# A change to a kernel

A Trainium2 kernel in raw Bass. Each change is traced through the code before it is run; then its result is given, and at the end why.

## The inputs

The reference program's inputs, by name, type and shape:

~~~text
L0_attn_x: float32 [1, 4096, 256]
L0_attn_Wq: float32 [256, 256]
L0_attn_bq: float32 [256]
L0_attn_Wk: float32 [2, 256, 256]
L0_attn_bk: float32 [2, 256]
L0_attn_Wv: float32 [2, 256, 256]
L0_attn_bv: float32 [2, 256]
L0_attn_Wo: float32 [256, 256]
L0_attn_bo: float32 [256]
L0_attn_ln_g: float32 [256]
L0_attn_ln_b: float32 [256]
L0_ffn_gate_w: float32 [256, 8]
L0_ffn_bias: float32 [8]
L0_ffn_up_w: float32 [8, 256, 1024]
L0_ffn_up_b: float32 [8, 1024]
L0_ffn_down_w: float32 [8, 1024, 256]
L0_ffn_down_b: float32 [8, 256]
L0_ffn_sw_up: float32 [256, 1024]
L0_ffn_sb_up: float32 [1024]
L0_ffn_sw_down: float32 [1024, 256]
L0_ffn_sb_down: float32 [256]
L0_c: float32 [1, 256]
L0_wmod: float32 [256, 1536]
~~~

## The kernel

This version passes the check below. Parts that the changes do not touch are left out, as marked.

~~~python
from contextlib import ExitStack
import concourse.bass as bass
from concourse import mybir
ALU = mybir.AluOpType
ACT = mybir.ActivationFunctionType
F32 = mybir.dt.float32
F32R = mybir.dt.float32r
BF16 = mybir.dt.bfloat16
U32 = mybir.dt.uint32
I32 = mybir.dt.int32
AX = mybir.AxisListType
P = 128
N, C = 4096, 256
NT = N // P
TG = 4
NG = NT // TG
CK = C // P
HEADS, D = 16, 16
KV = 2
E, TOPK = 8, 2
INNER = 4 * C
MK = INNER // P
# ... lines 23 to 30 left out
EPS_LN, EPS = 1e-5, 1e-6
HALF = 512
SRAW = 229312 - 2 * CK * INNER * 4
class Map:
    def __init__(self, nc, start):
        self.nc, self.at = nc, start
    def __call__(self, name, shape, dtype):
        size = 1
        for n in shape[1:]:
            size *= n
        size *= mybir.dt.size(dtype)
        t = self.nc.alloc_sbuf_tensor_at(name, shape, dtype, offset=self.at)
        self.at += -(-size // 64) * 64
        return t
def adaln_block(nc, x, Wq, bq, Wk, bk, Wv, bv, Wo, bo, ln_g, ln_b, gate_w, gate_b, up_w, up_b,
# ... lines 46 to 48 left out
    sem = lambda name: ctx.enter_context(nc.semaphore(name))
# ... lines 50 to 54 left out
    zero_v = sx[:, C:2 * C].rearrange("(p t) c -> p t c", t=NT)
    waited = sem("waited")
    def wait(eng, semaphore, value):
# ... lines 58 to 81 stand in the diff
    one_f = keep("one_f", [P, P], F32)
    x_at = keep.at
# ... lines 84 to 96 left out
    expo = keep("expo", [P, 2, 128], F32)
# ... lines 98 to 115 left out
    heads = att("heads", [P, P // D], F32)
    tri = att("tri", [P, P], BF16)
    one_b = att("one_b", [P, P], BF16)
    q_at = att.at
    qT = att("qT", [P, CK, NT * P], F32)
    after_q = att.at
    p1w = Map(nc, after_q)
    wkq = p1w("wkq", [P, 2, CK, (KV + 1) * C], F32R)
    wv = p1w("wv", [P, CK, KV * C], F32)
    bk_row = p1w("bk_row", [P, KV * C], F32)
    bv_row = p1w("bv_row", [P, KV * C], F32)
    bq_col = p1w("bq_col", [P, CK], F32)
    blocks = p1w("blocks", [P, P], F32)
# ... lines 129 to 134 stand in the diff
    ks_at = b1.at
    ks = b1("ks", [P, TG, KV * C], F32)
    ksq = b1("ksq", [P, 2, KV * C], F32)
    kn = b1("kn", [P, TG, KV * C], F32)
    kss = b1("kss", [P, TG, KV * HEADS], F32)
    kinv = b1("kinv", [P, TG, KV * HEADS], F32)
    ktmp = b1("ktmp", [P, TG, KV * HEADS], F32)
    bn0 = b1("bn0", [P, NT, 6], F32)
    lnb_rows = b1("lnb_rows", [P, CK, P], F32)
    lng_col = b1("lng_col", [P, CK], F32)
    lnb_col = b1("lnb_col", [P, CK], F32)
    gw_raw = b1("gw_raw", [P, CK, E], F32)
    ub_raw = b1("ub_raw", [E * MK, P], F32)
    bo_s = b1("bo_s", [P, C], F32)
    hole = [Map(nc, q_at + (k * NT * P + NT * P // 2) * 4) for k in range(CK)]
    mw_a = hole[0]("mw_a", [P, CK, 2 * C], F32)
    eye2 = hole[0]("eye2", [P, CK, C], F32)
    c_rows = hole[0]("c_rows", [P, CK, P], F32)
# ... lines 153 to 158 stand in the diff
    rowm = early("rowm", [P, 4, C], F32)
    gate_t = early("gate_t", [P, 2, 2, C], F32)
    woA = early("woA", [P, CK, C], F32)
    assert early.at <= wo_at
    bsum = Map(nc, wo_at + CK * C * 4)("bsum", [P, KV * C], F32)
    c_col = b1("c_col", [P, CK], F32)
    c_act = b1("c_act", [P, CK], F32)
    s_col = b1("s_col", [P, CK], F32)
    sa_col = b1("sa_col", [P, CK], F32)
    sa_rows = b1("sa_rows", [P, CK, P], F32)
    assert b1.at <= SRAW, (b1.at, SRAW)
    N_ROW = 9
    ld_c, ld_ma, ld_mb, ld_b, ld_row, ld_sh, ld_v = [sem(n) for n in (
        "ld_c", "ld_ma", "ld_mb", "ld_b", "ld_row", "ld_sh", "ld_v")]
    ld_w = [sem(f"ld_w{i}") for i in range(3)]
    x_in = [sem(f"x_in{g}") for g in range(5)]
    x_of = (0, 1, 2, 3, 3, 4, 4, 4)
    (consts, c_silu, c_spread, mod_mm, mod_ok, wt_mm, wa_ok, w_hi1, w_lo1, kb_mm, kb_ok, qb_mm, qb_ok, pool0,
     x_stat, x_mv, rs_ok, v_mm, v_raw, v_eye, v_done, vb_mm, vb_cp, row_mm, row_cp, wo_mm, wo_cp, wo_ga, wo_ln, wo_hi,
     bo_mm, bo_cp, ub_mm, ub_cp, lnb_ok) = [sem(n) for n in (
# ... lines 179 to 181 left out
        "lnb_ok")]
    names = ("xn_one", "xn_ok", "tp1", "hi1", "lo1", "k_mm", "k_ev", "k_silu", "k_sq", "k_red",
# ... lines 184 to 189 stand in the diff
    Gs = s1("Gs", [P, 4, C + 1], F32)
    sts = s1("sts", [P, 4, P], F32)
    GT = Map(nc, kraw_at)("GT", [P, 4, CK, P], F32)
    with ExitStack() as mem, nc.Block() as block:
        psG = mem.enter_context(nc.psum_tensor("psG", [P, 4, HALF], F32))
        psR = mem.enter_context(nc.psum_tensor("psR", [P, 2, HALF], F32))
        psT = mem.enter_context(nc.psum_tensor("psT", [P, 2, HALF], F32))
        @block.sync
        def _(sp):
# ... lines 199 to 221 left out
            ):
                sp.dma_start(dst, src).then_inc(ld_row, 16)
# ... lines 224 to 226 left out
            sp.wait_ge(v_done, 2 * KV + 1)
# ... lines 228 to 231 left out
        def _(pool):
            step = [0]
            def link(ins):
                step[0] += 1
                ins.then_inc(pool0, 1)
                pool.wait_ge(pool0, step[0])
            def rstd(g):
                at = slice(TG * g, TG * g + TG)
# ... lines 240 to 243 left out
                nc.gpsimd.tensor_tensor(rs1[:, 3, at], rs1[:, 2, at], rs1[:, 1, at], ALU.mult).then_inc(rs_ok, 1)
# ... lines 245 to 248 left out
            for k in range(CK):
                ins = nc.gpsimd.affine_select(out=eye2[:, k], in_=eye2[:, k], compare_op=ALU.not_equal, fill=1.0,
# ... lines 251 to 253 left out
            nc.gpsimd.memset(expo[:, 1], -0.5).then_inc(consts, 1)
# ... lines 255 to 311 left out
            def split(n):
                a, k, h = n // 4, n // 2 % 2, n % 2
                at = slice(h * INNER // 2, (h + 1) * INNER // 2)
                src = sraw[:, a, k, at]
                w = (su[:, :, k, at],
                     sd[:, :, k * MK // 2:(k + 1) * MK // 2].rearrange("p b m n -> p b (m n)")[:, :, at])[a]
                nc.gpsimd.tensor_copy(w[:, 0], src).then_inc(sw_hi, 1)
                pool.wait_ge(sw_hi, n + 1)
                nc.gpsimd.tensor_tensor(w[:, 1], src, f32(w[:, 0]), ALU.subtract).then_inc(sw_lo, 1)
# ... lines 321 to 323 left out
            pool.wait_ge(v_done, 2 * KV + 1)
# ... lines 325 to 329 left out
        def _(act):
# ... lines 331 to 342 left out
            def high(g, k):
                act.wait_ge(tp1, 2 * g + k + 1)
                nc.scalar.copy(hT[:, g % 2, 0, k], psT[:, k]).then_inc(hi1, 1)
# ... lines 346 to 362 left out
            def key(g, t):
# ... lines 364 to 370 left out
                nc.scalar.activation(ksq[:, t % 2], ks[:, t], ACT.Square, bias=expo[:, 0, 0:1]).then_inc(k_sq, 1)
            def query(g, o):
                act.wait_ge(q_mm, CK * g + o + 1)
                nc.scalar.activation(qT[:, o, HALF * g:HALF * g + HALF], psR[:, o], ACT.Silu,
                                     bias=bq_col[:, o:o + 1]).then_inc(q_silu, 1)
# ... lines 376 to 380 left out
            def values():
                for i in range(KV):
                    act.wait_ge(v_mm, i + 1)
                    nc.scalar.copy(wA[:, 3 + i].rearrange("p k n -> p (k n)"), psG[:, 1 + i]).then_inc(v_raw, 1)
# ... lines 385 to 390 left out
            def output():
                act.wait_ge(wo_mm, 1)
                nc.scalar.copy(woA[:].rearrange("p k n -> p (k n)"), psG[:, 0]).then_inc(wo_cp, 1)
                act.wait_ge(vb_mm, 1)
                nc.scalar.copy(bsum[:], psG[:, 1]).then_inc(vb_cp, 1)
                act.wait_ge(ub_mm, 1)
                nc.scalar.copy(ubias[:], psG[:, 2, 0:E * MK]).then_inc(ub_cp, 1)
                act.wait_ge(bo_mm, 1)
                nc.scalar.copy(bo_s[:], psG[:, 3, 0:C]).then_inc(bo_cp, 1)
            def project():
                act.wait_ge(wo_ga, 1)
                for k in range(CK):
# ... lines 403 to 411 stand in the diff
                if g + 1 < NG:
                    high(g + 1, 0)
# ... lines 414 to 421 left out
                    output()
                query(g, 1)
# ... lines 424 to 434 stand in the diff
            pe.wait_ge(c_silu, 1)
            pe.wait_ge(ld_ma, 16)
# ... lines 437 to 441 left out
            def weight(i, bank):
                for k in range(CK):
                    for o in range(CK):
                        mm = nc.tensor.transpose(psG[:, bank, k * C + o * P:k * C + (o + 1) * P],
                                                 wnat[:, i, o, k * P:(k + 1) * P], ident[:])
                return mm
            def turn(g, k):
                pe.wait_ge(xn_ok, TG * g + TG)
                if g:
                    pe.wait_ge(lo1, 2 * g - 1 + k)
# ... lines 452 to 474 left out
            def keys(g, t):
                if t == 0:
                    pe.wait_ge(lo1, 2 * g + 2)
# ... lines 478 to 483 left out
                elif g:
                    pe.wait_ge(q_silu, CK * (g - 1) + t + 1)
# ... lines 486 to 492 left out
            def queries(g, o):
                pe.wait_ge(k_ev, TG * g + 3 + o)
                if g == 0:
                    pe.wait_ge(w_lo1, 3 * CK)
                n = 0
                for k in range(CK):
                    for a, b in ((0, 0), (0, 1), (1, 0)):
                        col = KV * C + o * P
                        mm = nc.tensor.matmul(psR[:, o], wkq[:, b, k, col:col + P], hT[:, g % 2, a, k],
                                              start=(n == 0), stop=(n == 3 * CK - 1))
                        n += 1
                mm.then_inc(q_mm, 1)
# ... lines 505 to 524 left out
            def output():
# ... lines 526 to 529 left out
                nc.tensor.transpose(psG[:, 2, 0:E * MK], ub_raw[:], ident[0:E * MK, 0:E * MK]).then_inc(ub_mm, 1)
# ... lines 531 to 542 left out
            for g in range(NG):
# ... lines 544 to 556 left out
                if g + 1 < NG:
# ... lines 558 to 565 left out
                queries(g, 0)
                if g == 0:
                    output()
# ... lines 569 to 583 stand in the diff
            for j in range(4):
                kv, hf = j // 2, j % 2
                for k in range(CK):
                    at = kv * C + hf * P
# ... lines 588 to 593 stand in the diff
                dve.wait_ge(x_in[x_of[g]], 16 * x_of.count(x_of[g]))
                for n in range(TG * g, TG * g + TG):
# ... lines 596 to 605 left out
            def rest(i):
                col = (0, C, KV * C)[i]
# ... lines 608 to 614 left out
            nc.vector.tensor_copy(c_rows[:], c_act[:].unsqueeze(2).broadcast_to([P, CK, P])).then_inc(c_spread, 1)
# ... lines 616 to 621 left out
            nc.vector.tensor_copy(sa_rows[:], psG[:, 0, 0:CK].unsqueeze(2).broadcast_to([P, CK, P])).then_inc(mod_ok, 1)
# ... lines 623 to 625 left out
            def low(g, k):
                dve.wait_ge(hi1, 2 * g + k + 1)
                nc.vector.tensor_tensor(hT[:, g % 2, 1, k], psT[:, k], f32(hT[:, g % 2, 0, k]), ALU.subtract
                                        ).then_inc(lo1, 1)
# ... lines 630 to 634 left out
            nc.vector.tensor_tensor(bk_row[:], psR[:, 1], bk_row[:], ALU.add).then_inc(kb_ok, 1)
# ... lines 636 to 645 left out
            flat = lambda t: t[:].rearrange("p t h -> p (t h)")
            def body(g, more):
                def evac(t):
# ... lines 649 to 651 left out
                    nc.vector.tensor_tensor(kraw[:, t % 2], psR[:, t % 2], bk_row[:], ALU.add).then_inc(k_ev, 1)
# ... lines 653 to 657 left out
                def link(ins):
                    n[0] += 1
                    ins.then_inc(k_inv, 1)
                    dve.wait_ge(k_inv, INVERSE * g + n[0])
# ... lines 662 to 688 left out
                inverse_norm(link, flat(kinv), flat(kss), flat(ktmp))
                assert n[0] == INVERSE
                if g + 3 < NG:
                    statistics(g + 3)
            for g in range(NG):
# ... lines 694 to 699 stand in the diff
            dve.wait_ge(g_tp, 1)
            nc.vector.tensor_copy(GT[:, 0:2].rearrange("p j k n -> p (j k n)"), psT[:, 0]).then_inc(g_tc, 1)
            dve.wait_ge(s_mm, 1)
            dve.wait_ge(g_cp, 4)
            dve.wait_ge(v_done, 2 * KV + 1)
            for j in range(4):
                kv, hf = j // 2, j % 2
                nc.vector.scalar_tensor_tensor(sts[:, j], bv_row[:, kv * C + hf * P:kv * C + hf * P + P],
                                               Gs[:, j, C:C + 1], psR[:, 0, j * P:(j + 1) * P],
                                               ALU.mult, ALU.add).then_inc(s_dve, 1)
            dve.wait_ge(s_dve, 4)
            for hf in range(CK):
                nc.vector.scalar_tensor_tensor(sts[:, hf], sts[:, hf], float(N) ** -KV, sts[:, 2 + hf],
                                               ALU.mult, ALU.mult).then_inc(s_dve, 1)
# ... lines 714 to 723 stand in the diff
    rs2 = b2("rs2", [P, 2, 2, TG], F32)
    zT = b2("zT", [P, 2, CK, HALF], F32R)
    z2 = b2("z2", [P, TG, C], F32)
    lgT = z2[0:E, 0:HALF // C].rearrange("e a c -> e (a c)")
    h2 = b2("h2", [P, 2, TG, ROW], F32)
    h2T = b2("h2T", [P, 2, 2, CK, HALF], F32R)
    gf = b2("gf", [P, 2, HALF], F32)
    ghi = b2("ghi", [P, 3, HALF], F32R)
    glo = b2("glo", [P, 3, HALF], F32R)
# ... lines 733 to 769 left out
    W = CK * INNER
# ... lines 771 to 774 left out
    tb_c, tb_d, tb_pool, tab_ok, pad_st, db_in, up_in, dn_in, w_hi, w_ok = [sem(n) for n in (
# ... lines 776 to 780 left out
    def weights(sp, e):
        sp.dma_start(raw_up[:], up_v[bass.ds(e, 1)].rearrange("a p k n -> p (a k) n")).then_inc(up_in, 16)
        sp.dma_start(raw_dn[:], down_v[bass.ds(e, 1)].rearrange("a p k n -> p (a k) n")).then_inc(dn_in, 16)
    def split_hi(act, n, s, which=(0, 1)):
        for i in which:
            wait(act, (up_in, dn_in)[i], 16 * n + 16)
            src = (raw_up, raw_dn)[i][:].rearrange("p k n -> p (k n)")
            dst = (wup, wdn)[i][s][:, 0].rearrange("p k n -> p (k n)")
            for h in range(2):
                at = slice(h * W // 2, (h + 1) * W // 2)
                nc.scalar.copy(dst[:, at], src[:, at]).then_inc(w_hi, 1)
    def split_lo(dve, n, s, which=(0, 1)):
        for i in which:
            src = (raw_up, raw_dn)[i][:].rearrange("p k n -> p (k n)")
            hi, lo = [(wup, wdn)[i][s][:, a].rearrange("p k n -> p (k n)") for a in range(2)]
            for h in range(2):
                at = slice(h * W // 2, (h + 1) * W // 2)
# ... lines 798 to 808 stand in the diff
        body(0, 0, True, False)
        body(1, 1, True, True)
        body(2, 0, True, True)
        with eng.Fori(1, NG // 2 - 1) as i:
            body(2 * i + 1, 1, True, True)
            body(2 * i + 2, 0, True, True)
        body(NG - 1, 1, True, True)
        body(NG, 0, False, True)
    PASSES = ((0, 0), (0, 1), (1, 0))
    with ExitStack() as mem, nc.Block() as block:
        psU = mem.enter_context(nc.psum_tensor("psU", [P, 2, HALF], F32))
        psY = mem.enter_context(nc.psum_tensor("psY", [P, 2, HALF], F32))
# ... lines 821 to 842 stand in the diff
                        for k in range(CK):
                            at = (t % 2) * C + k * P
                            mm = nc.tensor.matmul(psO[:, at:at + P], q5[:, k, t * P:(t + 1) * P], state[:, k],
                                                  start=True, stop=True)
                    mm.then_inc(o_mm, 1)
                def turn_z(k):
                    pe.wait_ge(zo_ok, TG * g + TG)
                    if later(g, 1):
                        pe.wait_ge(th_lo, 2 * g - 1 + k)
                    for t in range(TG):
                        mm = nc.tensor.transpose(psZ[:, k, t * P:(t + 1) * P], oz[:, t, k * P:(k + 1) * P], ident[:])
                    mm.then_inc(tz_mm, 1)
                def attend(h):
                    pe.wait_ge(x_ev, 2 * g + 1) if h else pe.wait_ge(o_ev, 2 * g + 2)
# ... lines 857 to 867 left out
                def turn_h(k):
                    pe.wait_ge(h2_ok, TG * g + TG)
                    pe.wait_ge(tz_lo, 2 * g + 1 + k)
                    for t in range(TG):
                        mm = nc.tensor.transpose(psZ[:, k, t * P:(t + 1) * P], h2[:, q, t, k * P:(k + 1) * P], ident[:])
                    mm.then_inc(th_mm, 1)
                def gate():
                    pe.wait_ge(th_lo, 2 * f + 2)
                    if later(f, 1):
# ... lines 877 to 881 left out
                                                  start=(n == 0), stop=(n == 5))
                            n += 1
# ... lines 884 to 891 stand in the diff
                    mm.then_inc(gt_mm, 1)
                def rank():
                    pe.wait_ge(rt_oh, f + 1)
                    nc.tensor.matmul(psM[:, RANK:RANK + TG * E], tri[:], ohb[:].rearrange("p t e -> p (t e)"),
                                     start=True, stop=False, skip_group_check=True)
                    for t in range(TG - 1):
                        n = TG - 1 - t
                        nc.tensor.matmul(psM[:, RANK + (t + 1) * E:RANK + TG * E].rearrange("p (t e) -> p t e", e=E),
                                         one_b[:], ohb[:, t:t + 1].broadcast_to([P, n, E]), start=False,
                                         stop=(t == TG - 2), skip_group_check=True)
                    for t in range(TG):
                        mm = nc.tensor.matmul(psM[:, TOTAL:TOTAL + E], one_b[:], ohb[:, t], start=(t == 0),
# ... lines 904 to 917 left out
                def down(m):
                    pe.wait_ge(u_lo, MK * f + m + 1)
                    if m == 0 and later(f, 1):
# ... lines 921 to 928 left out
                def chunk(m):
                    if ffn_on:
                        if m < MK:
# ... lines 932 to 939 stand in the diff
                if att_on:
                    outs(0)
                if ffn_on:
                    turn_gate()
# ... lines 944 to 949 stand in the diff
                    up(4)
                if att_on:
# ... lines 952 to 955 left out
                if not att_on:
                    rank()
                if att_on:
                    attend(0)
                chunk(5)
                if att_on:
                    attend(1)
                if ffn_on and att_on:
# ... lines 964 to 966 left out
                if att_on:
                    turn_h(0)
                    turn_h(1)
            staggered(pe, body)
        @block.scalar
# ... lines 972 to 983 stand in the diff
                def gelu(m):
                    act.wait_ge(u_mm, MK * f + m + 1)
                    if later(f, 1) or m >= 2:
                        act.wait_ge(u_lo, MK * f + m - 1)
                    nc.scalar.activation(gf[:, m % 2], psU[:, m % 2], ACT.Gelu, bias=sbu[:, m:m + 1]).then_inc(u_g, 1)
                    act.wait_ge(u_g, MK * f + m + 1)
                    if later(f, 1) or m >= 3:
                        act.wait_ge(d_mm, MK * f + m - 2)
                    nc.scalar.copy(ghi[:, m % 3], gf[:, m % 2]).then_inc(u_hi, 1)
# ... lines 993 to 1000 stand in the diff
                        gelu(m)
                if att_on:
                    high(tz_mm, tz_hi, zT, 0)
                    high(tz_mm, tz_hi, zT, 1)
# ... lines 1005 to 1007 left out
                if att_on:
                    if not (isinstance(g, int) and g == NG - 1):
                        g2 = g + 1
# ... lines 1011 to 1017 stand in the diff
            split_hi(act, 0, 0)
            act.wait_ge(sh_ev, 2 * NG)
            act.dma_start(shd_v[:, TG * (NG - 1):NT, :], sh[:]).then_inc(sh_st, 16)
        @block.vector
        def _(dve):
            def body(g, q, att_on, ffn_on):
                f, r = g - 1, 1 - q
# ... lines 1025 to 1048 stand in the diff
                    wait(dve, o_ev, 2 * g + h + 1)
                    for t in (2 * h, 2 * h + 1):
                        nc.vector.bn_stats(bn2[:, 0, t], oz[:, t]).then_inc(self2, 1)
                    for t in (2 * h, 2 * h + 1):
                        wait(dve, self2, 8 * g + t + 1)
                        nc.vector.bn_aggr(mv2[:, 0, t], bn2[:, 0, t]).then_inc(stat2, 1)
                def out_norm():
                    dve.wait_ge(rstd2, 2 * g + 1)
                    for t in range(TG):
                        nc.vector.tensor_scalar(oz[:, t], oz[:, t], mv2[:, 0, t, 0:1], rs2[:, 0, 1, t:t + 1],
                                                ALU.subtract, ALU.mult).then_inc(zo_ok, 1)
                def low_z(k):
                    dve.wait_ge(tz_hi, 2 * g + k + 1)
                    nc.vector.tensor_tensor(zT[:, 1, k], psZ[:, k], f32(zT[:, 0, k]), ALU.subtract).then_inc(tz_lo, 1)
                def x_read(h):
# ... lines 1064 to 1070 left out
                    for t in (2 * h, 2 * h + 1):
                        wait(dve, self2, 8 * g + TG + t + 1)
                        nc.vector.bn_aggr(mv2[:, 1, t], bn2[:, 1, t]).then_inc(stat2, 1)
                def x_mean():
                    if later(g, 1):
                        dve.wait_ge(h2_ok, TG * g)
                    for t in range(TG):
                        wait(dve, stat2, 8 * g + TG + t + 1)
                        nc.vector.scalar_tensor_tensor(z2[:, t], tile(t), mv2[:, 1, t, 0:1], scale_b[:],
                                                       ALU.subtract, ALU.mult).then_inc(z2_ok, 1)
                def x_norm():
                    dve.wait_ge(rstd2, 2 * g + 2)
# ... lines 1083 to 1100 left out
                def step(ins):
                    n[0] += 1
                    ins.then_inc(rt_dve, 1)
                    wait(dve, rt_dve, ROUTE * f + n[0])
# ... lines 1105 to 1119 left out
                def choose():
# ... lines 1121 to 1133 left out
                    for k in range(TOPK):
                        last = nc.vector.tensor_tensor(wd[:, k], oh[:, k], wt[:, :, k:k + 1].broadcast_to([P, TG, E]),
# ... lines 1136 to 1140 left out
                def place():
# ... lines 1142 to 1153 left out
                    assert n[0] == ROUTE
                    nc.vector.sem_inc(pos_ok, 1)
                def shared_read():
                    dve.wait_ge(d_mm, MK * f + MK)
                    if later(f, 1):
                        dve.wait_ge(sh_st, 16 * f)
                    for h in range(2):
                        nc.vector.scalar_tensor_tensor(sh[:, 2 * h:2 * h + 2],
                                                       psY[:, h].rearrange("p (t c) -> p t c", c=C), 0.1,
# ... lines 1163 to 1171 stand in the diff
                    out_read(0)
                if ffn_on:
                    gate_read()
                low_g(0)
                if att_on:
# ... lines 1177 to 1180 left out
                if att_on:
                    out_norm()
                low_g(2)
# ... lines 1184 to 1194 stand in the diff
                    x_mean()
                if tail:
                    place()
                    dve.wait_ge(rt_dve, ROUTE * NG)
                    table_experts()
                low_g(5)
# ... lines 1201 to 1206 stand in the diff
                if tail:
                    table_slots()
# ... lines 1209 to 1211 left out
                if tail:
                    split_lo(dve, 0, 0)
# ... lines 1214 to 1219 stand in the diff
                ins.then_inc(tb_d, 1)
                dve.wait_ge(tb_d, tn[0])
            per_tile = lambda a: a.unsqueeze(1).broadcast_to([P, ETL, a.shape[-1]])
            def table_experts():
# ... lines 1224 to 1226 left out
                link(nc.vector.tensor_tensor(tcmp, run[:].unsqueeze(2).broadcast_to([P, E, NT // 2]), io_k[:], ALU.is_gt))
                link(nc.vector.tensor_reduce(ntl[:], tcmp, AX.X, ALU.add))
                link(nc.vector.tensor_tensor(tsel[:], upto[:], ntl[:].unsqueeze(1).broadcast_to([P, E, E]), ALU.mult))
                link(nc.vector.tensor_reduce(tend[:], tsel[:], AX.X, ALU.add))
                link(nc.vector.tensor_tensor(gecm[:], io_t[:].unsqueeze(2).broadcast_to([P, ETL, E]), per_tile(tend[:]),
# ... lines 1232 to 1265 left out
            pf_ok = sem("pf_ok")
            staggered(dve, body)
        @block.gpsimd
        def _(pool):
            def body(g, q, att_on, ffn_on):
                f, r = g - 1, 1 - q
                def rstd(i):
                    wait(pool, stat2, 8 * g + TG * (i + 1))
                    nc.gpsimd.tensor_scalar(rs2[:, i, 0], mv2[:, i, :, 1], EPS_LN, None, ALU.add).then_inc(rse2, 1)
                    wait(pool, rse2, 2 * g + i + 1)
                    nc.gpsimd.tensor_tensor(rs2[:, i, 1], rs2[:, i, 0], expo[:, 1, 0:TG], ALU.pow).then_inc(rstd2, 1)
                def bias(g):
# ... lines 1278 to 1298 left out
            def link(ins):
                n[0] += 1
                ins.then_inc(tb_pool, 1)
                wait(pool, tb_pool, n[0])
# ... lines 1303 to 1314 left out
        def _(sp):
# ... lines 1316 to 1319 left out
            for f in range(NG - 1):
                sp.wait_ge(sh_ev, 2 * f + 2)
                sp.dma_start(shd_v[:, bass.ds(TG * f, TG), :], sh[:]).then_inc(sh_st, 16)
                sp.wait_ge(x_ev, 2 * f + 2)
                sp.dma_start(xr_v[:, bass.ds(TG * f, TG), :], X[:, bass.ds(TG * f, TG), :]).then_inc(x_st, 16)
# ... lines 1325 to 1328 left out
            for e in range(E):
                row = entry(sp, padt, e, E * REG - TR)
                sp.dma_start(hs[bass.ds(row, TR), :].rearrange("(h p) c -> p h c", p=P),
                              prow[:].unsqueeze(1).broadcast_to([P, 2, ROW])).then_inc(pad_st, 16)
            sp.wait_ge(x_ev, 2 * NG)
            sp.dma_start(xr_v[:, TG * (NG - 1):NT, :], X[:, TG * (NG - 1):NT, :]).then_inc(x_st, 16)
            sp.wait_ge(sh_st, 16 * NG)
            sp.wait_ge(x_st, 16 * NG)
            sp.wait_ge(zero_st, 16 * NG)
# ... lines 1338 to 1361 left out
    (ht_mm, ht_hi, ht_lo, eu_mm, eu_g, eu_hi, eu_lo, ey_mm, ey_ev, y_ok, s_ok, b_ok, ix_c, ix_ok, io_ok, f_c, f_s,
     ) = [sem(n) for n in names]
    h_in = [sem(f"h_in{i}") for i in range(2)]
    g_in = [sem(f"g_in{i}") for i in range(2)]
    w_st = [sem(f"w_st{i}") for i in range(2)]
    o_st = [sem(f"o_st{i}") for i in range(2)]
    m_in = [sem(f"m_in{i}") for i in range(2)]
    MC = MK // 2
    def tiles(eng, body, last=None):
# ... lines 1371 to 1392 left out
    with ExitStack() as mem, nc.Block() as block:
# ... lines 1394 to 1397 left out
        def _(sp):
# ... lines 1399 to 1426 left out
            sp.wait_ge(scat, 16 * TG * TOPK * NG)
# ... lines 1428 to 1495 left out
        def _(act):
# ... lines 1497 to 1505 left out
            def high(j, u):
                act.wait_ge(ht_mm, j + 1)
                nc.scalar.copy(eT[:, u, 0].rearrange("p k n -> p (k n)"), psH[:]).then_inc(ht_hi, 1)
            def chunk(j, u, e, c):
# ... lines 1510 to 1512 left out
                for m in range(2):
                    nc.scalar.activation(gu[:, c % 2, m], psU[:, c, m * TR:(m + 1) * TR], ACT.Gelu,
                                         bias=ubias[:, bass.ds(e * MK + 2 * c + m, 1)]).then_inc(eu_g, 1)
# ... lines 1516 to 1518 left out
                nc.scalar.copy(gTh[:, u, 2 * c:2 * c + 2], gu[:, c % 2]).then_inc(eu_hi, 1)
# ... lines 1520 to 1552 left out
        def _(dve):
# ... lines 1554 to 1568 left out
            def targets(j, u, i):
# ... lines 1570 to 1574 left out
                nc.vector.tensor_scalar(own[:], iota_h[:], rowf[:, bass.ds(j, 1)], None, ALU.add).then_inc(ix_c, 1)
# ... lines 1576 to 1578 left out
                nc.vector.scalar_tensor_tensor(widx[:, u], sec[:], float(BIG), half, ALU.mult, ALU.add).then_inc(ix_ok, 1)
                nc.vector.scalar_tensor_tensor(oidx[:, u], sec[:], -float(BIG), tok, ALU.mult, ALU.add).then_inc(ix_ok, 1)
            def result(j, u, e):
# ... lines 1582 to 1584 left out
                nc.vector.tensor_tensor(yc[:], psE[:, u].rearrange("p (h c) -> p h c", c=C),
                                        dbias[:, bass.ds(e, 1), :].broadcast_to([P, 2, C]), ALU.add).then_inc(ey_ev, 1)
# ... lines 1587 to 1598 left out
            def largest(j):
# ... lines 1600 to 1602 left out
                nc.vector.tensor_scalar(top[:, 0], top[:, 0], EPS, None, ALU.add).then_inc(f_c, 1)
                wait(dve, f_c, 3 * j + 2)
                nc.vector.reciprocal(top[:, 1], top[:, 0]).then_inc(f_c, 1)
# ... lines 1606 to 1657 left out
        def _(pool):
# ... lines 1659 to 1668 left out
            def body(j, u, more, i):
# ... lines 1670 to 1672 left out
                for h in range(2):
                    first = bass.IndirectOffsetOnAxis(ap=widx[:, u, h:h + 1], axis=0)
# ... lines 1675 to 1715 left out
~~~

## The check

Each version is built for the chip and then run in the instruction-level simulator with its race detector on. The run must end, and the outputs must be finite and agree with the reference within bounds. A version can fail by a data race, a semaphore race, a deadlock, NaN or inf, wrong values, a read of memory that it has not written, or a refusal by the build. The simulator fills memory that was never written with NaN and refuses most reads of bytes that still belong to an earlier tile.

## Change 1, to the kernel above

~~~diff
--- before.py
+++ after.py
@@ -58,24 +58,19 @@
         eng.wait_ge(semaphore, value)
         if not isinstance(value, int):
             eng.sem_inc(waited, 1)
-    def rsqrt(link, y, x, t, between=lambda n: None):
+    def inverse_guess(link, y, x, t):
         link(nc.vector.tensor_scalar(t.bitcast(I32), x.bitcast(I32), 1, None, ALU.logical_shift_right))
         link(nc.vector.tensor_scalar(y.bitcast(I32), t.bitcast(I32), -1.0, float(0x5F3759DF), ALU.mult, ALU.add))
+    def inverse_step(link, y, x, t, n):
+        link(nc.vector.tensor_tensor(t, y, y, ALU.mult))
+        link(nc.vector.scalar_tensor_tensor(t, x, -0.5, t, ALU.mult, ALU.mult))
+        if n == 2:
+            link(nc.vector.scalar_tensor_tensor(t, y, -EPS, t, ALU.mult, ALU.add))
+        link(nc.vector.scalar_tensor_tensor(y, t, 1.5, y, ALU.add, ALU.mult))
+    def inverse_norm(link, y, x, t):
+        inverse_guess(link, y, x, t)
         for n in range(3):
-            between(n)
-            link(nc.vector.tensor_tensor(t, y, y, ALU.mult))
-            link(nc.vector.scalar_tensor_tensor(t, x, -0.5, t, ALU.mult, ALU.mult))
-            link(nc.vector.scalar_tensor_tensor(y, t, 1.5, y, ALU.add, ALU.mult))
-    RSQRT = 11
-    def inverse_norm(link, y, x, t):
-        link(nc.vector.tensor_scalar(t.bitcast(I32), x.bitcast(I32), 1, None, ALU.logical_shift_right))
-        link(nc.vector.tensor_scalar(y.bitcast(I32), t.bitcast(I32), -1.0, float(0x5F3759DF), ALU.mult, ALU.add))
-        for n in range(3):
-            link(nc.vector.tensor_tensor(t, y, y, ALU.mult))
-            link(nc.vector.scalar_tensor_tensor(t, x, -0.5, t, ALU.mult, ALU.mult))
-            if n == 2:
-                link(nc.vector.scalar_tensor_tensor(t, y, -EPS, t, ALU.mult, ALU.add))
-            link(nc.vector.scalar_tensor_tensor(y, t, 1.5, y, ALU.add, ALU.mult))
+            inverse_step(link, y, x, t, n)
     INVERSE = 12
     keep = Map(nc, -(-nc.sbuf_base // 64) * 64)
     ident = keep("ident", [P, P], F32)
@@ -129,6 +124,7 @@
     b1 = Map(nc, p1w.at)
     XR = 3
     xn = b1("xn", [P, XR, TG, C + 1], F32)
+    hT_at = b1.at
     hT = b1("hT", [P, 2, 2, CK, HALF], F32R)
     kraw_at = b1.at
     kraw = b1("kraw", [P, 2, KV * C], F32)
@@ -153,6 +149,14 @@
     mw_b = hole[1]("mw_b", [P, CK, 4 * C], F32)
     assert hole[0].at <= q_at + NT * P * 4 and hole[1].at <= q_at + 2 * NT * P * 4
     sraw = Map(nc, SRAW)("sraw", [P, 2, CK, INNER], F32)
+    sq_a = Map(nc, SRAW)("sq_a", [P, TG, CK, HALF], F32)
+    sq_b = Map(nc, hT_at)("sq_b", [P, 3, CK, HALF], F32)
+    square_of = lambda g: sq_b[:, g - 1] if 1 <= g <= 3 else sq_a[:, (g + 3) % TG if g == 0 else g - TG]
+    b2 = Map(nc, after_q)
+    q5 = b2("q5", [P, CK, HALF], F32)
+    nq = b2("nq", [P, 3, NG * TG * HEADS], F32)
+    NQ = TG * HEADS
+    assert b2.at <= after_q + 2 * CK * (KV + 1) * C * 4
     early = Map(nc, phase)
     wnat = early("wnat", [P, 2 * KV + 2, CK, C], F32)
     wA = early("wA", [P, 2 * KV + 1, CK, C], F32)
@@ -184,6 +188,7 @@
              "k_inv", "k_n", "g_mm", "q_mm", "q_silu", "sw_hi", "sw_lo")
     (xn_one, xn_ok, tp1, hi1, lo1, k_mm, k_ev, k_silu, k_sq, k_red, k_inv, k_n, g_mm, q_mm, q_silu,
      sw_hi, sw_lo) = [sem(n) for n in names]
+    sq_ok, q_pre, nm_mm, nm_ev, rq_ok = [sem(n) for n in ("sq_ok", "q_pre", "nm_mm", "nm_ev", "rq_ok")]
     later = lambda g, n: not isinstance(g, int) or g >= n
     g_cp, g_tp, g_tc, s_mm, s_dve = [sem(n) for n in ("g_cp", "g_tp", "g_tc", "s_mm", "s_dve")]
     s1 = Map(nc, ks_at)
@@ -403,9 +408,16 @@
                     nc.scalar.activation(woA[:, k], woA[:, k], ACT.Copy, scale=lng_col[:, k:k + 1]).then_inc(wo_ln, 1)
                 act.wait_ge(wo_ln, CK)
                 nc.scalar.copy(wo[:, 0], woA[:]).then_inc(wo_hi, 1)
+            def square(g):
+                act.wait_ge(q_silu, CK * g + CK)
+                nc.scalar.activation(square_of(g), qT[:, :, HALF * g:HALF * g + HALF], ACT.Square, bias=expo[:, 0, 0:1]
+                                     ).then_inc(sq_ok, 1)
             for g in range(NG):
                 key(g, 0)
                 key(g, 1)
+                if g == NG - 1:
+                    act.wait_ge(sw_lo, 8)
+                    square(0)
                 if g == 0:
                     rows()
                     values()
@@ -424,11 +436,19 @@
                 if g + 2 < NG:
                     for t in range(TG):
                         normal(g + 2, t)
+            act.wait_ge(q_mm, CK * NG)
+            nc.scalar.activation(q5[:], qT[:, :, 0:HALF], ACT.Identity, bias=expo[:, 0, 0:1]).then_inc(q_pre, 1)
+            for g in (1, 2, 3):
+                square(g)
             for j in (2, 3):
                 act.wait_ge(g_mm, TG * NG)
                 nc.scalar.copy(Gs[:, j], psG[:, j, 0:C + 1]).then_inc(g_cp, 1)
             act.wait_ge(g_tp, 2)
-            nc.scalar.copy(GT[:, 2:4].rearrange("p j k n -> p (j k n)"), psT[:, 1]).then_inc(g_tc, 1)
+            nc.scalar.copy(GT[:, 2:4].rearrange("p j k n -> p (j k n)"), psR[:, 1]).then_inc(g_tc, 1)
+            for g in range(TG, NG):
+                if g == NG - 1:
+                    act.wait_ge(nm_mm, 1)
+                square(g)
         @block.tensor
         def _(pe):
             pe.wait_ge(xn_one, 1)
@@ -569,15 +589,30 @@
                 if g:
                     sums(g - 1, 3)
                 queries(g, 1)
+            def norms(g, tiles):
+                pe.wait_ge(sq_ok, g + 1)
+                for t in tiles:
+                    for k in range(CK):
+                        at = g * NQ + t * HEADS + k * (P // D)
+                        mm = nc.tensor.matmul(psT[:, 1, at:at + P // D], square_of(g)[:, k, t * P:(t + 1) * P], heads[:],
+                                              start=True, stop=True)
+                if tiles[-1] == TG - 1:
+                    mm.then_inc(nm_mm, 1)
+            pe.wait_ge(lo1, 2 * NG)
+            norms(0, (0, 1, 2, 3))
             for t in range(TG):
                 sums(NG - 1, t)
+            norms(1, (0, 1))
+            pe.wait_ge(q_silu, CK * NG)
             for j in range(4):
                 pe.wait_ge(g_cp, 4)
                 for k in range(CK):
                     at = (j % 2) * C + k * P
-                    mm = nc.tensor.transpose(psT[:, j // 2, at:at + P], Gs[:, j, k * P:(k + 1) * P], ident[:])
+                    mm = nc.tensor.transpose((psT[:, 0], psR[:, 1])[j // 2][:, at:at + P], Gs[:, j, k * P:(k + 1) * P],
+                                             ident[:])
                 if j % 2:
                     mm.then_inc(g_tp, 1)
+            norms(1, (2, 3))
             pe.wait_ge(g_tc, 2)
             pe.wait_ge(v_done, 2 * KV + 1)
             pe.wait_ge(q_silu, CK * NG - 1)
@@ -588,6 +623,8 @@
                     mm = nc.tensor.matmul(psR[:, 0, j * P:(j + 1) * P], GT[:, j, k], wv[:, k, at:at + P],
                                           start=(k == 0), stop=(k == CK - 1))
             mm.then_inc(s_mm, 1)
+            norms(2, (0, 1, 2, 3))
+            norms(3, (0, 1, 2, 3))
         @block.vector
         def _(dve):
             def statistics(g):
@@ -694,6 +731,16 @@
                 body(g, g + 1 < NG)
             for t in range(TG):
                 unit(NG - 1, t)
+            nn = [0]
+            def chain(ins):
+                nn[0] += 1
+                ins.then_inc(rq_ok, 1)
+                dve.wait_ge(rq_ok, nn[0])
+            dve.wait_ge(nm_mm, 1)
+            nc.vector.tensor_copy(nq[:, 0, 0:NQ], psT[:, 1, 0:NQ]).then_inc(nm_ev, 1)
+            dve.wait_ge(nm_ev, 1)
+            inverse_norm(chain, nq[:, 1, 0:NQ], nq[:, 0, 0:NQ], nq[:, 2, 0:NQ])
+            assert nn[0] == INVERSE
             dve.wait_ge(g_mm, TG * NG)
             for j in (0, 1):
                 nc.vector.tensor_copy(Gs[:, j], psG[:, j, 0:C + 1]).then_inc(g_cp, 1)
@@ -714,10 +761,6 @@
             dve.wait_ge(s_dve, 6)
             for hf in range(CK):
                 nc.vector.tensor_tensor(state[:, hf], sts[:, hf], blocks[:], ALU.mult)
-    b2 = Map(nc, after_q)
-    q5 = b2("q5", [P, CK, HALF], F32)
-    qsq = b2("qsq", [P, CK, HALF], F32)
-    nq = b2("nq", [P, 4, TG * HEADS], F32)
     oz = b2("oz", [P, TG, C], F32)
     bn2 = b2("bn2", [P, 2, TG, 6], F32)
     mv2 = b2("mv2", [P, 2, TG, 2], F32)
@@ -798,11 +841,11 @@
                 dve.wait_ge(w_hi, 4 * n + 2 * i + h + 1)
                 ins = nc.vector.tensor_tensor(lo[:, at], src[:, at], f32(hi[:, at]), ALU.subtract)
             ins.then_inc(w_ok, 1)
-    names = ("q_pre", "nm_mm", "nm_ev", "rq_ok", "o_mm", "o_ev", "stat2", "self2", "rse2",
+    names = ("o_mm", "o_ev", "stat2", "self2", "rse2",
              "rstd2", "zo_ok", "tz_mm", "tz_hi", "tz_lo", "xb_ok", "a_mm", "x_ev", "z2_ok", "h2_set", "h2_ok",
              "th_mm", "th_hi", "th_lo", "gt_row", "gt_cp", "gt_mm", "gt_ev", "gt_sc", "rt_dve", "rt_oh", "rt_mm", "pos_ok",
              "scat", "u_mm", "u_g", "u_hi", "u_lo", "d_mm", "sh_ev", "sh_st", "x_st", "zero_st")
-    (q_pre, nm_mm, nm_ev, rq_ok, o_mm, o_ev, stat2, self2, rse2, rstd2, zo_ok, tz_mm, tz_hi,
+    (o_mm, o_ev, stat2, self2, rse2, rstd2, zo_ok, tz_mm, tz_hi,
      tz_lo, xb_ok, a_mm, x_ev, z2_ok, h2_set, h2_ok, th_mm, th_hi, th_lo, gt_row, gt_cp, gt_mm, gt_ev, gt_sc, rt_dve, rt_oh,
      rt_mm, pos_ok, scat, u_mm, u_g, u_hi, u_lo, d_mm, sh_ev, sh_st, x_st, zero_st) = [sem(n) for n in names]
     def staggered(eng, body):
@@ -821,22 +864,22 @@
         psZ = mem.enter_context(nc.psum_tensor("psZ", [P, 2, HALF], F32))
         psO = mem.enter_context(nc.psum_tensor("psO", [P, HALF], F32))
         psM = mem.enter_context(nc.psum_tensor("psM", [P, HALF], F32))
-        NORM, GATE, RANK, TOTAL = 0, 64, 96, 128
+        GATE, RANK, TOTAL = 64, 96, 128
         @block.tensor
         def _(pe):
             def body(g, q, att_on, ffn_on):
                 f, r = g - 1, 1 - q
-                def norms():
-                    pe.wait_ge(q_pre, 2 * g + 2)
-                    if later(g, 2):
-                        pe.wait_ge(rt_dve, 20 * g - 20)
+                def norms(n):
+                    pe.wait_ge(sq_ok, n + 1)
                     for t in range(TG):
                         for k in range(CK):
-                            at = NORM + t * HEADS + k * (P // D)
-                            mm = nc.tensor.matmul(psM[:, at:at + P // D], qsq[:, k, t * P:(t + 1) * P], heads[:],
+                            at = n * NQ + t * HEADS + k * (P // D)
+                            mm = nc.tensor.matmul(psM[:, at:at + P // D], square_of(n)[:, k, t * P:(t + 1) * P], heads[:],
                                                   start=True, stop=True)
                     mm.then_inc(nm_mm, 1)
                 def outs(h):
+                    if not h:
+                        pe.wait_ge(q_pre, g + 1)
                     if later(g, 1) or h:
                         pe.wait_ge(o_ev, 2 * g + 1) if h else pe.wait_ge(x_ev, 2 * g)
                     for t in (2 * h, 2 * h + 1):
@@ -884,8 +927,8 @@
                     mm.then_inc(gt_row, 1)
                 def turn_gate():
                     wait(pe, gt_cp, f + 1)
-                    if att_on:
-                        wait(pe, nm_ev, g + 1)
+                    if isinstance(f, int) and f == 0:
+                        pe.wait_ge(nm_ev, 2)
                     for t in range(TG):
                         mm = nc.tensor.transpose(psM[:, GATE + t * E:GATE + (t + 1) * E],
                                                  lgT[:, t * P:(t + 1) * P], ident[0:E, 0:E])
@@ -932,8 +975,6 @@
                             up(m)
                         if m >= 2:
                             down(m - 2)
-                if att_on:
-                    norms()
                 if ffn_on:
                     gate()
                 chunk(0)
@@ -944,6 +985,9 @@
                 chunk(1)
                 if att_on:
                     outs(1)
+                if isinstance(g, int) and g == 0:
+                    for n in range(TG, NG):
+                        norms(n)
                 chunk(2)
                 chunk(3)
                 if ffn_on:
@@ -972,12 +1016,6 @@
         def _(act):
             def body(g, q, att_on, ffn_on):
                 f, r = g - 1, 1 - q
-                def queries():
-                    if later(g, 1):
-                        act.wait_ge(o_mm, 2 * g)
-                    src = qT[:, :, bass.ds(HALF * g, HALF)]
-                    nc.scalar.activation(q5[:], src, ACT.Identity, bias=expo[:, 0, 0:1]).then_inc(q_pre, 1)
-                    nc.scalar.activation(qsq[:], src, ACT.Square, bias=expo[:, 0, 0:1]).then_inc(q_pre, 1)
                 def high(mm, out, dst, k):
                     act.wait_ge(mm, 2 * g + k + 1)
                     nc.scalar.copy(dst[:, 0, k], psZ[:, k]).then_inc(out, 1)
@@ -993,8 +1031,6 @@
                 def score():
                     act.wait_ge(gt_ev, f + 1)
                     nc.scalar.activation(sc[:], lg[:], ACT.Sigmoid).then_inc(gt_sc, 1)
-                if att_on and isinstance(g, int) and g == 0:
-                    queries()
                 if ffn_on:
                     score()
                     for m in range(4):
@@ -1011,7 +1047,6 @@
                         act.wait_ge(o_mm, 2 * g2)
                         src = qT[:, :, bass.ds(HALF * g2, HALF)]
                         nc.scalar.activation(q5[:], src, ACT.Identity, bias=expo[:, 0, 0:1]).then_inc(q_pre, 1)
-                        nc.scalar.activation(qsq[:], src, ACT.Square, bias=expo[:, 0, 0:1]).then_inc(q_pre, 1)
                     high(th_mm, th_hi, h2T[:, q], 0)
                     high(th_mm, th_hi, h2T[:, q], 1)
             staggered(act, body)
@@ -1025,24 +1060,16 @@
                 def tile(t):
                     return X[:, bass.ds(TG * g + t, 1), :].rearrange("p a c -> p (a c)")
                 def norm_read():
-                    dve.wait_ge(nm_mm, g + 1)
-                    nc.vector.tensor_copy(nq[:, 0], psM[:, NORM:NORM + TG * HEADS]).then_inc(nm_ev, 1)
-                def norm_inverse():
-                    n = [0]
-                    STEPS = RSQRT + 3
-                    def link(ins):
-                        n[0] += 1
-                        ins.then_inc(rq_ok, 1)
-                        dve.wait_ge(rq_ok, STEPS * g + n[0])
-                    dve.wait_ge(nm_ev, g + 1)
-                    rsqrt(link, nq[:, 2], nq[:, 0], nq[:, 3])
-                    link(nc.vector.tensor_scalar(nq[:, 0], nq[:, 2], EPS, 1.0, ALU.mult, ALU.add))
-                    link(nc.vector.reciprocal(nq[:, 3], nq[:, 0]))
-                    link(nc.vector.tensor_tensor(nq[:, 1], nq[:, 2], nq[:, 3], ALU.mult))
-                    assert n[0] == STEPS
+                    dve.wait_ge(nm_mm, NG)
+                    nc.vector.tensor_copy(nq[:, 0, NQ:], psM[:, NQ:]).then_inc(nm_ev, 1)
+                    dve.wait_ge(nm_ev, 2)
+                    inverse_guess(chain, nq[:, 1, NQ:], nq[:, 0, NQ:], nq[:, 2, NQ:])
+                def norm_step(n):
+                    inverse_step(chain, nq[:, 1, NQ:], nq[:, 0, NQ:], nq[:, 2, NQ:], n)
+                first = isinstance(g, int) and g == 0
                 def out_read(h):
                     dve.wait_ge(o_mm, 2 * g + h + 1)
-                    inv = nq[:, 1, 2 * h * HEADS:(2 * h + 2) * HEADS].unsqueeze(2).broadcast_to([P, 2 * HEADS, D])
+                    inv = nq[:, 1, bass.ds(NQ * g + 2 * h * HEADS, 2 * HEADS)].unsqueeze(2).broadcast_to([P, 2 * HEADS, D])
                     nc.vector.tensor_tensor(oz[:, 2 * h:2 * h + 2].rearrange("p t (h d) -> p (t h) d", d=D),
                                             psO[:].rearrange("p (h d) -> p h d", d=D), inv, ALU.mult
                                             ).then_inc(o_ev, 1)
@@ -1163,9 +1190,6 @@
                                                        sbd_row[:].unsqueeze(1).broadcast_to([P, 2, C]),
                                                        ALU.mult, ALU.add).then_inc(sh_ev, 1)
                 tail = not att_on
-                if att_on:
-                    norm_read()
-                    norm_inverse()
                 if ffn_on:
                     gate_copy()
                 if att_on:
@@ -1184,11 +1208,16 @@
                 if att_on:
                     low_z(0)
                     low_z(1)
+                if first:
+                    norm_read()
+                    norm_step(0)
                 low_g(3)
                 if ffn_on:
                     choose()
                 if att_on:
                     x_read(0)
+                if first:
+                    norm_step(1)
                 low_g(4)
                 if att_on:
                     x_read(1)
@@ -1201,6 +1230,8 @@
                 low_g(6)
                 if att_on:
                     x_norm()
+                if first:
+                    norm_step(2)
                 low_g(7)
                 if ffn_on and not tail:
                     place()
@@ -1214,6 +1245,11 @@
                 if att_on:
                     low_h(0)
                     low_h(1)
+            nn = [INVERSE]
+            def chain(ins):
+                nn[0] += 1
+                ins.then_inc(rq_ok, 1)
+                dve.wait_ge(rq_ok, nn[0])
             tn = [0]
             def link(ins):
                 tn[0] += 1
~~~

### Trace

1. Hunks in order.
- H1: `rsqrt` and `RSQRT` go; `inverse_norm` splits into `inverse_guess` and `inverse_step`.
- H2: `hT_at` recorded.
- H3: new `sq_a` (on `sraw`), `sq_b` (from `hT_at`), `square_of`; `b2`, `q5` and a larger `nq` move up.
- H4: `sq_ok, q_pre, nm_mm, nm_ev, rq_ok` created in block 1.
- H5: ScalarE `square(g)`; `square(0)` at g=7 after `sw_lo` 8.
- H6: ScalarE writes `q5`, squares 1-3, reads `psR[:, 1]` into `GT`, squares 4-7.
- H7: TensorE `norms` into `psT[:, 1]`; transposes j=2,3 go to `psR[:, 1]`.
- H8: `norms(2)`, `norms(3)` after `s_mm`.
- H9: VectorE copies `psT[:, 1, 0:NQ]` to `nq` and inverts it.
- H10, H11: old `b2` head, `qsq` and semaphore names removed.
- H12: block-2 `norms(n)` into `psM`; `outs(0)` waits `q_pre`.
- H13: `turn_gate` waits `nm_ev` 2 at f=0.
- H14, H15: per-group `norms()` removed; `norms(4..7)` at g=0.
- H16-H18: block-2 `queries()` and the `qsq` square removed.
- H19-H23: `norm_read` copies `psM[:, NQ:]`; `norm_step`; `out_read` index; `chain`.

2. Counts. `inverse_guess` links 2, the steps 3+3+4, total 12 = `INVERSE`. Block 2's `chain` starts at 12 and adds 12 at g=0, which lies outside the `Fori`. Consistent.

3. `square_of`: g=0 gives `sq_a[:, 3]`; 1..3 give `sq_b[:, 0..2]`; 4..7 give `sq_a[:, 0..3]`. Groups 0 and 7 share slot 3. `square(7)` waits `nm_mm` 1, raised by the last matmul of `norms(0)`. The Trainium skill, page "TensorE: Matmul & The Clock Gate", states that matmuls complete in program order, so all reads of slot 3 are done. `sq_ok` comes in the order 0..7, so `sq_ok >= g+1` names square g.

4. `sq_a` is 4·2·512·4 = 16384 B, equal to `sraw` (2·2·1024·4). `square(0)` waits `sw_lo` 8; `split(n)` runs n=0..7 and its subtract is the last reader. Covered for all later ScalarE squares too.

5. `sq_b` is 3·4096 = 12288 B. `hT` is 2·2·2·512·4 = 16384 B, so `sq_b` stays inside `hT` and misses `kraw`/`GT`. The last `hT` matmul is in `queries(7, 1)`; `act.wait_ge(q_mm, CK * NG)` = 16 precedes squares 1-3. VectorE's `low` reads of `hT` finish before `lo1`, which `keys` waits for ahead of those matmuls.

6. `q5` and `nq` lie on `wkq`: 4096 + 3·512·4 = 10240 B ≤ 12288, so the assert holds. The `q5` write follows `q_mm` 16. Does the VectorE write of `nq` follow the last `wkq` read? It waits `nm_mm` 1, and `norms(0)` is issued after `queries(7, 1)` on TensorE. Ordered. `b2` grows by 10240 − (4096+4096+1024) = 1024 B; the total cannot be formed.

7. `psR[:, 1]` as transpose target: the last reader is `query(7, 1)`, covered by the new `pe.wait_ge(q_silu, CK * NG)`. ScalarE reads it after `g_tp` 2. The `s_mm` matmuls use `psR[:, 0]`, another bank, after `g_tc` 2. Nothing left open here.

8. `psT[:, 1]` first write: `pe.wait_ge(lo1, 2 * NG)` = 16 covers `low(7, 1)`, which itself waited `hi1`. The columns are `g*64 + t*16 + k*8`: group 0 takes 0..63, group 1 64..127, group 3 up to 255. All lie in one bank, since `psT[:, 1]` is 512 fp32 = 2 KiB. Each matmul is its own start/stop group, so no partial sum is broken.

9. VectorE reads that bank: `dve.wait_ge(nm_mm, 1)`, then `nc.vector.tensor_copy(nq[:, 0, 0:NQ], psT[:, 1, 0:NQ]).then_inc(nm_ev, 1)`. TensorE goes on after `norms(0)` with `sums(7, 0..3)` and then `norms(1, (0, 1))`, writing columns 64..95 of the same bank on all 128 partitions. Does anything order that write against the copy? `norms` waits only `sq_ok` 2, a ScalarE count. No printed TensorE line of block 1 waits `nm_ev`.

10. Indirect order through `sums`. VectorE issues `unit(7, 0..3)` before the copy. The bodies of `sums` and `unit` are left out. Whatever `sums(7, t)` waits for from VectorE precedes the `g_mm` 32 wait, and the only VectorE increments between the units and that wait are the new `nm_ev` and `rq_ok`, which unchanged code cannot name. In the other direction, the copy waits only `nm_mm` 1 and `unit`, which precede `norms(1, (0, 1))`. So neither access is ordered before the other. The Trainium skill, page "PSUM — Partial Sum Buffer", states that two engines on one bank and quadrant collide even at disjoint columns. The timing is close too: the last unit releases both the copy and `sums(7, 3)`. Finding: a bank conflict between a TensorE write and a VectorE read.

11. Later writes. `norms(1, (2, 3))` follows `pe.wait_ge(g_cp, 4)`. Two of those increments come from VectorE copies issued after `dve.wait_ge(nm_ev, 1)`. These and `norms(2)`, `norms(3)` are ordered after the read; only the pair in step 10 is exposed.

12. Block 2 `norm_read` copies `psM[:, 64:512]`, groups 1..7. Block 2's `norms` writes only n=4..7, columns 256..511 of `psM`. Groups 1..3 were written under the name `psT[:, 1]`. Allocation order: block 1 has `psG` 4 banks, `psR` 2, `psT` 2, so `psT[:, 1]` is the eighth; block 2 has `psU` 2, `psY` 2, `psZ` 2, `psO` 1, `psM` 1, so `psM` is the eighth. The bytes coincide only if placement follows this order. Under the name `psM`, columns 64..255 have no writer before this read, because `GATE`, `RANK` and `TOTAL` writes start at f=0, later. The simulator refuses most reads of bytes that still belong to an earlier tile. Second finding: a read of another tile's data, certain on every schedule that reaches it.

13. Values, had the read been allowed. `start=True` clears bits, not data, so columns 64..255 survive `norms(4..7)`. `nm_mm` reaches 4 in block 1 and 8 = `NG` after `norms(7)`. `turn_gate` at f=0 waits `nm_ev` 2 before overwriting column 64 on. `out_read` at g=0 uses `nq[:, 1, 0:64]` from block 1, g=1 uses 64..127 after `norm_step(2)` and its `chain` wait, g=7 ends at 512.

14. Removed waits. The old `norms()` carried `q_pre` and `rt_dve`. `outs(0)` now waits `q_pre` g+1: one increment in block 1, one per prefetch, so 8 at g=7. The old `turn_gate` wait on `nm_ev` g+1 is gone for f≥1; `wait(pe, gt_cp, f + 1)` remains and `gate_copy` is a VectorE step. The lines of `place` reading `psM` are left out. No deadlock shows: `square(0)` needs only GpSimd's splits, and the lines placing those are left out.

15. Weighing. The race of step 10 is in block 1 and is met first. It rests on a missing semaphore order, which holds on every schedule; it is reported if the race detector treats disjoint columns of one bank as a conflict, and the check counts bank conflicts as races. The stale read of step 12 comes later, in block 2 at g=0, and would be the failure if the first went unreported. Forecast: failure by a data race on `psT[:, 1]`, with the `psM` read as the next candidate.

Verdict before the run: it fails with a data race (chance of passing: 10 in 100).

### Result

The version failed with a data race.

~~~text
PsumBankConflict: PSUM bank conflict (core 0): PE WRITE(psT) and the earlier DVE READ(psT) both use PSUM bank 7, partitions 0-31, and nothing orders them: the earlier instruction is DVE instruction #290 and engine PE is only synchronized with DVE instructions through #289.
Prior Instruction I-2033 : DVE TensorCopy wait:S[nm_mm]>=1 out=[dt.float32@nq_114_set:[[1536, 128], [1, 64]]] in=[dt.float32@psT_set+512:[[1024, 128], [1, 64]]]  update:S[nm_ev]++1
Current Instruction I-1391 :  PE Matmult wait:S[sq_ok]>=2 out=[dt.float32@psT_set+576:[[1024, 128], [1, 8]]] in=[dt.float32@heads_80_set:[[8, 128], [1, 8]], dt.float32@sq_b_112_set:[[3072, 128], [1, 128]]] start_tensor_calc=True stop_tensor_calc=True tile_size=(128, 128) tile_position=(0, 0) 
~~~

## Trying a fix

Step 10 found this fault. DVE #290, the `nm_ev` copy, reads columns 0-63 of `psT[:, 1]`, bank 7; the PE write at +576, column 64, is `norms(1, (0, 1))`, waiting only `sq_ok` 2. PE must wait `nm_ev` 1 there; step 11's later writes inherit that order.

~~~diff
--- before.py
+++ after.py
@@ -603,4 +603,5 @@
             for t in range(TG):
                 sums(NG - 1, t)
+            pe.wait_ge(nm_ev, 1)
             norms(1, (0, 1))
             pe.wait_ge(q_silu, CK * NG)
~~~

The wait puts the copy's completion before every later block-1 write to bank 7. No cycle appears: the copy needs `nm_mm` 1 and the units, and `norms(0)` and all `sums` calls stand ahead of the wait. The second `nm_ev` increment follows in block 2. The remaining risk is step 12: `psM` must take over the eighth bank with columns 64 to 255 still readable. Raw tensors placed in the same order probably allow that. Chance of passing: 82 in 100.

The patched version read memory that it had not written, or went out of bounds.

~~~text
RuntimeError: Attempt to read data for psum tensor psM (id: 8) accessed memory that's potentially conflicting with
  - psT (line 201, 
~~~

### A second try, on top of the first

The first fault is gone; the one named in step 12, which it had hidden, now shows. The message, cut after "line 201", refuses a read of `psM` whose bytes conflict with `psT`. `norm_read` copies `psM[:, NQ:]`, columns 64 to 511, but block 2's `norms(4)` to `norms(7)` write only 256 to 511; groups 1 to 3 were written as `psT[:, 1]` in block 1. A repair must read those through `psT` before block 1 closes it. After `norms(3)`, `nm_mm` is 4, so VectorE can then copy columns 64 to 255 into the surviving `nq`, and `norm_read` takes only the rest. That adds an `nm_ev` increment: `norm_read` and `turn_gate` must wait for 3, or `turn_gate` would stop too early.

~~~diff
--- before.py
+++ after.py
@@ -763,4 +763,6 @@
             for hf in range(CK):
                 nc.vector.tensor_tensor(state[:, hf], sts[:, hf], blocks[:], ALU.mult)
+            dve.wait_ge(nm_mm, TG)
+            nc.vector.tensor_copy(nq[:, 0, NQ:TG * NQ], psT[:, 1, NQ:TG * NQ]).then_inc(nm_ev, 1)
     oz = b2("oz", [P, TG, C], F32)
     bn2 = b2("bn2", [P, 2, TG, 6], F32)
@@ -930,5 +932,5 @@
                     wait(pe, gt_cp, f + 1)
                     if isinstance(f, int) and f == 0:
-                        pe.wait_ge(nm_ev, 2)
+                        pe.wait_ge(nm_ev, 3)
                     for t in range(TG):
                         mm = nc.tensor.transpose(psM[:, GATE + t * E:GATE + (t + 1) * E],
@@ -1063,6 +1065,6 @@
                 def norm_read():
                     dve.wait_ge(nm_mm, NG)
-                    nc.vector.tensor_copy(nq[:, 0, NQ:], psM[:, NQ:]).then_inc(nm_ev, 1)
-                    dve.wait_ge(nm_ev, 2)
+                    nc.vector.tensor_copy(nq[:, 0, TG * NQ:], psM[:, TG * NQ:]).then_inc(nm_ev, 1)
+                    dve.wait_ge(nm_ev, 3)
                     inverse_guess(chain, nq[:, 1, NQ:], nq[:, 0, NQ:], nq[:, 2, NQ:])
                 def norm_step(n):
~~~

Every column is now read under the name it was written with, and the two copies fill columns 64 to 511 of `nq` row 0 before `inverse_guess`. The new copy follows the last block-1 write to its bank, and nothing in block 1 waits for it, so no cycle arises. It relies on the block's end to order it before block 2, as the unsignalled `state` writes already do. Left-out readers or memory aliases in block 2 remain the risk. Chance of passing: 84 in 100.

The patched version passed the check.

Both faults are gone in the simulator; the patched version was not run on a chip. The patch cures them, adding one VectorE copy and giving up the overlap of `norms(1, (0, 1))` with the first copy. "A repair must read those through `psT`" is too strong: rerunning `norms(1)` to `norms(3)` into `psM` would also do if their squares survive. That `turn_gate` "must wait for 3" is not shown either: `gate_copy` of the second body stands after `norm_read` and its wait on VectorE, so the `gt_cp` wait may already give that order, if `gate_copy`, whose lines are left out, raises `gt_cp`. Raising `turn_gate` to 3 was not tested alone. The first try's guess that raw tensors placed in the same order "probably allow that" was wrong.

## Why change 1 failed

The Trainium skill, page "PSUM — Partial Sum Buffer", states the first rule: two engines on one bank and quadrant collide even at disjoint columns. On a chip an overlap raises `PSUM_COLLISION` and can give the copy wrong data (not run). Before the change this pair did not exist: the norms were written and copied within the second block as `psM`, and `turn_gate` waited `nm_ev` g+1.

The second rule: the simulator refuses most reads through a new tensor of bytes that still belong to an earlier one, this `tensor_copy` out of `psM` among them. The old `norms()` wrote the copied columns under the name that `norm_read` used.

The trace in hindsight. Steps 9 and 10 decided the first failure and step 12 the second; they hold. The first result settles the doubt of step 15: the detector treats disjoint columns of one bank as a conflict. "bank 7" confirms step 12's placement of `psT[:, 1]`, and the first try's message, which names `psM` and `psT` together, bears out the overlap and the refusal called "certain". Step 10 rested on the left-out `sums` and `unit`; synchronization through #289 agrees with it. Step 4's range n=0..7 and step 14's deadlock check rested on left-out lines. Step 13's case of an allowed read was not run.

To carry over. When a change packs several matmul results into one PSUM bank and another engine reads the first while TensorE goes on, check that the next write to that bank is ordered after the read, by the reader's completion semaphore or by a later increment that follows it, as `g_cp` does in step 11. Disjoint columns in the same 32-partition quadrant do not separate the two accesses. Results that must outlive a PSUM tensor have to be copied out under its own name before a later tensor takes its bytes, or computed again under the later name.
